# A change to a kernel

A Trainium2 kernel in raw Bass. Each change is traced through the code before it is run; then its result is given, and at the end why.

## The inputs

From the reference program:

~~~python
kernel_name = 'mk_decoder_preln_d1_seqx_r8_0d26a7'
~~~

The reference program's inputs, by name, type and shape:

~~~text
x: float32 [4, 256, 256]
ctx_1024: float32 [4, 256, 128]
L0_attn_q_w: float32 [256, 256]
L0_attn_q_b: float32 [256]
L0_attn_k_w: float32 [256, 256]
L0_attn_k_b: float32 [256]
L0_attn_v_w: float32 [256, 256]
L0_attn_v_b: float32 [256]
L0_attn_o_w: float32 [256, 256]
L0_attn_o_b: float32 [256]
L0_xattn_Wq: float32 [128, 128]
L0_xattn_bq: float32 [128]
L0_xattn_Wk: float32 [128, 128]
L0_xattn_bk: float32 [128]
L0_ffn_W1: float32 [1024, 256]
L0_ffn_W2: float32 [256, 1024]
L0_ffn_W3: float32 [1024, 256]
~~~

## The kernel

This version passes the check below. Parts that the changes do not touch are left out, as marked.

~~~python
# ... lines 1 to 8 stand in the diff
    TOK, D = x.shape
    T = TOK // P
    B = 4
    S = TOK // B
    G, TG = 2, T // 2
    N = TG * P
    K = D // P
    HD = 16
    HC = P // HD
    H = w1T.shape[1]
    J = H // P
    LN_EPS, Z_EPS = 1e-5, 1e-6
    RSQRT_SEED = 0x5F3759DF
# ... lines 22 to 24 left out
    ctx = ExitStack()
    with ctx:
        def sb(name, shape, dt=f32):
            return ctx.enter_context(nc.sbuf_tensor(name, shape, dt))
        def sem(name):
            return ctx.enter_context(nc.semaphore(name))
        res = sb("res", [P, T, D])
        ln = sb("ln", [P, T, D])
# ... lines 33 to 37 left out
        kvs = sb("kvs", [P, T, 2 * K, KVW])
        ctx_sb = sb("ctx_sb", [P, TOK])
        ek = ctx_sb[:, :].rearrange("p (t c) -> p t c", c=D)
        wqkv = [sb("wqkv_hi", [P, K, 3 * D], f32r), sb("wqkv_lo", [P, K, 3 * D], f32r)]
        wqkv_raw = kvs[:, :, :, :].rearrange("p t c w -> p (t c w)")[:, 0:K * 3 * D].rearrange(
            "p (k n) -> p k n", k=K)
        wo = sb("wo", [P, K, D])
        wxq = sb("wxq", [P, 2, P])
        xqk = sb("xqk", [P, B, 2, S])
        att = xqk
        attT = sb("attT", [P, B, K, S])
        w13_raw = sb("w13_raw", [P, 2, H])
        w13 = [sb("w13_hi", [P, 2, K, H], f32r), sb("w13_lo", [P, 2, K, H], f32r)]
        w2a = sb("w2a", [P, J, D])
        w2b = sb("w2b", [P, J, D])
        w2s = [sb("w2s_hi", [P, 2, D], f32r), sb("w2s_lo", [P, 2, D], f32r)]
        w2 = [sb("w2_hi", [P, J, D], f32r), sb("w2_lo", [P, J, D], f32r)]
        kvx = sb("kvx", [P, B, K, P + HC])
# ... lines 56 to 77 stand in the diff
        zs = sb("zs", [P, K, HC])
        rz = sb("rz", [P, K, HC])
        bank = [ctx.enter_context(nc.psum_tensor(f"bank{i}", [P, 512], f32)) for i in range(8)]
        ring_at = {"wide": 0, "up": 0, "late": 0}
        RINGS = {"wide": (0, 1, 2, 3, 4, 5, 6, 7), "up": (0, 1, 2), "late": (3, 4, 5)}
        ACC = (6, 7)
        where = {}
        before = {}
        last_in = [None] * 8
        def place(unit, ring):
            b = RINGS[ring][ring_at[ring] % len(RINGS[ring])] if isinstance(ring, str) else ring
# ... lines 89 to 101 stand in the diff
        xqk_done = sem("xqk_done")
        max_done = sem("max_done")
        exp_done = sem("exp_done")
        att_done = sem("att_done")
# ... lines 106 to 114 left out
        attn_done = sem("attn_done")
        aT_done = sem("aT_done")
        xob_done = sem("xob_done")
        x1_done = sem("x1_done")
        x2_done = sem("x2_done")
        ready = sem("ready")
        wqkv_hi = sem("wqkv_hi_done")
        wqkv_lo = sem("wqkv_lo_done")
# ... lines 123 to 129 left out
        silu_done = sem("silu_done")
        hid_done = sem("hid_done")
        hid_hi = sem("hid_hi_done")
        hid_lo = sem("hid_lo_done")
        out_done = sem("out_done")
        stored = sem("stored")
        def emptied(unit):
            kind, n = unit
# ... lines 138 to 151 stand in the diff
            for j in range(J):
                place(("gate", g * J + j), "up")
# ... lines 154 to 160 stand in the diff
        def _(sp):
            def load(name, dst, src):
                sp.dma_start(dst, src).then_inc(loaded[name], 16)
# ... lines 164 to 172 stand in the diff
                for k in range(K):
                    n = 2 * i + k
                    if n >= 2:
                        sp.wait_ge(w13_lo, n - 1)
                        sp.wait_ge(w13_hi, n - 1)
                    load(f"{m}{k}", w13_raw[:, n % 2, :], w[k * P:(k + 1) * P, :])
            ot = tiles(out)
            for n in range(2 * G):
                sp.wait_ge(out_done, n + 1)
                sp.dma_start(ot[:, 2 * n:2 * n + 2, :], res[:, 2 * n:2 * n + 2, :]).then_inc(stored, 16)
# ... lines 183 to 195 stand in the diff
                nc.gpsimd.tensor_tensor(half, half, ob[:, :].unsqueeze(1).to_broadcast([P, TG, D]),
                                        ALU.add).then_inc(xob_done, 1)
            residual_bias(0)
            pool.wait_ge(loaded["w2"], 16)
            src, dst = w2a, w2b
            for s, step in enumerate((1, 2, 4)):
# ... lines 202 to 205 left out
                nc.gpsimd.tensor_tensor(o[:, :, 0, :], a[:, :, 0, :], a[:, :, 1, :], ALU.add).then_inc(fly, 1)
# ... lines 207 to 209 left out
                    residual_bias(1)
            for n in range(4):
                pool.wait_ge(w2s_hi, n + 1)
                if n:
                    pool.wait_ge(mm["w2h"], n)
                nc.gpsimd.tensor_tensor(w2s[1][:, :, :], w2b[:, 2 * n:2 * n + 2, :], w2s[0][:, :, :],
                                        ALU.subtract).then_inc(w2s_lo, 1)
                if n in (0, 2):
                    for m in (n, n + 1):
                        pool.wait_ge(loaded[("w10", "w11", "w30", "w31")[m]], 16)
                        pool.wait_ge(w13_hi, m + 1)
                        nc.gpsimd.tensor_tensor(w13[1][:, m // 2, m % 2, :], w13_raw[:, m % 2, :],
                                                w13[0][:, m // 2, m % 2, :], ALU.subtract).then_inc(w13_lo, 1)
            for i in range(G * J):
                pool.wait_ge(hid_done, i + 1)
                pool.wait_ge(hid_hi, i + 1)
                if i >= 3:
                    pool.wait_ge(mm["down"], i - 2)
                nc.gpsimd.tensor_tensor(hs[1][:, i % 3, :], hid[:, i % 2, :], hs[0][:, i % 3, :],
                                        ALU.subtract).then_inc(hid_lo, 1)
        @block.scalar
# ... lines 231 to 258 stand in the diff
                                     ACT.Identity, bias=xqb[:, which:which + 1]).then_inc(xqk_done, 1)
            def softmax_exp(b):
                act.wait_ge(max_done, b + 1)
                for i in range(2):
                    last = nc.scalar.activation(att[:, b, i, :], bank[where["energy", b]][:, i * S:(i + 1) * S],
                                                ACT.Exp, bias=nmx[:, b, i:i + 1], accum_out=sums[:, b, i:i + 1])
                last.then_inc(exp_done, 1)
            def turn_hi(layer, n):
                act.wait_ge(mm[f"lnT{layer}"], n + 1)
                copy(lnT[0][:, n // 2, n % 2, :], bank[where[f"lnT{layer}", n]][:, :], turned_hi[layer])
# ... lines 269 to 274 stand in the diff
            def turn_att(b):
                act.wait_ge(mm["attT"], b + 1)
                copy(attT[:, b, :, :].rearrange("p k s -> p (k s)"), bank[where["attT", b]][:, :], attT_done)
# ... lines 278 to 284 stand in the diff
                g, m = n // 2, n % 2
                src = bank[where["q", n]][:, :]
                nc.scalar.activation(eq[:, m, :], src, ACT.Relu, scale=-1.0, bias=qbn[:, m:m + 1]).then_inc(q_clamped, 1)
                nc.scalar.activation(qp[:, g, m, :], src, ACT.Identity, bias=qb1[:, m:m + 1])
                act.wait_ge(q_clamped, n + 1)
                nc.scalar.activation(eq[:, m, :], eq[:, m, :], ACT.Exp, scale=-1.0).then_inc(q_exp, 1)
            def k_part(t):
                act.wait_ge(kv_done, t + 1)
                if t >= TG:
                    act.wait_ge(k_done, t - TG + 1)
                e = ek[:, t % TG, :]
                nc.scalar.activation(e.rearrange("p (k c) -> p k c", k=K), kvs[:, t, 0:K, 0:P],
                                     ACT.Relu, scale=-1.0, bias=one[:, 0:1]).then_inc(k_clamped, 1)
                act.wait_ge(k_clamped, t + 1)
                nc.scalar.activation(e, e, ACT.Exp, scale=-1.0).then_inc(k_exp, 1)
            def split_w13(m):
                act.wait_ge(loaded[("w10", "w11", "w30", "w31")[m]], 16)
                copy(w13[0][:, m // 2, m % 2, :], w13_raw[:, m % 2, :], w13_hi)
            def split_w2(n):
                act.wait_ge(fly, 6)
                if n:
                    act.wait_ge(mm["w2h"], n)
                    act.wait_ge(w2s_lo, n)
                copy(w2s[0][:, :, :], w2b[:, 2 * n:2 * n + 2, :], w2s_hi)
            def turned_w2(n):
                act.wait_ge(mm["w2h"], n + 1)
                nc.scalar.activation(w2[0][:, 2 * n:2 * n + 2, :].rearrange("p j d -> p (j d)"),
                                     bank[where["w2h", n]][:, :], ACT.Copy, scale=HAD_SCALE).then_inc(w2_hi, 1)
            def silu(i):
                act.wait_ge(mm["gate"], i + 1)
                if i >= 2:
                    act.wait_ge(hid_done, i - 1)
                nc.scalar.activation(gated[:, i % 2, :], bank[where["gate", i]][:, :], ACT.Silu).then_inc(silu_done, 1)
            def hidden_hi(i):
                act.wait_ge(hid_done, i + 1)
# ... lines 320 to 329 stand in the diff
            softmax_exp(1)
            q_parts(0)
# ... lines 332 to 376 stand in the diff
        def _(dve):
            links = [0]
            def link(ins):
                links[0] += 1
# ... lines 381 to 420 stand in the diff
                nc.vector.tensor_tensor(lnT[1][:, n // 2, n % 2, :], bank[where[f"lnT{layer}", n]][:, :],
                                        lnT[0][:, n // 2, n % 2, :].bitcast(f32),
                                        ALU.subtract).then_inc(turned_lo[layer], 1)
            def row_max(b):
                dve.wait_ge(mm["energy"], b + 1)
                nc.vector.reduce_max(nmx[:, b, :], bank[where["energy", b]][:, :].rearrange("p (i s) -> p i s", i=2),
                                     AX.X, negate=True).then_inc(max_done, 1)
            def softmax_norm(b):
                dve.wait_ge(exp_done, b + 1)
                link(nc.vector.reciprocal(rsum[:, b, :], sums[:, b, :]))
                settle()
                for i in range(2):
                    last = nc.vector.tensor_scalar(att[:, b, i, :], att[:, b, i, :], rsum[:, b, i:i + 1], None, ALU.mult)
                last.then_inc(att_done, 1)
# ... lines 435 to 438 left out
            def kv_bias(t):
                dve.wait_ge(mm["kv"], t + 1)
                nc.vector.tensor_tensor(kvs[:, t, :, 0:P], bank[where["kv", t]][:, :].rearrange("p (c w) -> p c w", w=P),
                                        kvb[:, :].rearrange("p (c w) -> p c w", w=P), ALU.add).then_inc(kv_done, 1)
            def k_elu(t):
                dve.wait_ge(k_exp, t + 1)
                k1 = kvs[:, t, 0:K, 0:P]
                nc.vector.tensor_tensor(k1, ek[:, t % TG, :].rearrange("p (k c) -> p k c", k=K), k1,
                                        ALU.max).then_inc(k_done, 1)
            def kv_blocks(b):
                dve.wait_ge(mm["kvm"], b + 1)
                src = bank[where["kvm", b]][:, 0:K * KVW].rearrange("p (k w) -> p k w", k=K)
                nc.vector.tensor_tensor(kvx[:, b, :, 0:P], src[:, :, 0:P],
                                        headmask.unsqueeze(1).to_broadcast([P, K, P]), ALU.mult)
                nc.vector.tensor_tensor(kvx[:, b, :, P:P + HC], src[:, :, P:P + 1].to_broadcast([P, K, HC]),
                                        headcols.unsqueeze(1).to_broadcast([P, K, HC]), ALU.mult).then_inc(kvx_done, 1)
            def attn_rows(t):
                dve.wait_ge(mm["attn"], t + 1)
                src = bank[where["attn", t]][:, 0:K * (P + HC)].rearrange("p (k w) -> p k w", k=K)
                link(nc.vector.tensor_scalar(zs[:, :, :], src[:, :, P:P + HC], Z_EPS, None, ALU.add))
                settle()
                link(nc.vector.reciprocal(rz[:, :, :], zs[:, :, :]))
                settle()
                nc.vector.tensor_tensor(ln[:, t, :].rearrange("p (k h e) -> p k h e", k=K, h=HC),
                                        src[:, :, 0:P].rearrange("p k (h e) -> p k h e", h=HC),
                                        rz[:, :, :].unsqueeze(3).to_broadcast([P, K, HC, HD]),
                                        ALU.mult).then_inc(attn_done, 1)
            def add_residual(kind, n, done):
                dve.wait_ge(mm[kind], n + 1)
                two = res[:, 2 * n:2 * n + 2, :].rearrange("p t c -> p (t c)")
                nc.vector.tensor_tensor(two, bank[where[kind, n]][:, :], two, ALU.add).then_inc(done, 1)
            def w2_low(n):
                dve.wait_ge(w2_hi, n + 1)
                dve.wait_ge(mm["w2h"], n + 1)
                nc.vector.scalar_tensor_tensor(out=w2[1][:, 2 * n:2 * n + 2, :].rearrange("p j d -> p (j d)"),
                                               in0=bank[where["w2h", n]][:, :], scalar=HAD_SCALE,
                                               in1=w2[0][:, 2 * n:2 * n + 2, :].rearrange("p j d -> p (j d)").bitcast(f32),
                                               op0=ALU.mult, op1=ALU.subtract).then_inc(w2_lo, 1)
            def hidden(i):
                dve.wait_ge(silu_done, i + 1)
                dve.wait_ge(mm["lin"], i + 1)
# ... lines 480 to 482 left out
                nc.vector.tensor_tensor(hid[:, i % 2, :], bank[where["lin", i]][:, :], gated[:, i % 2, :],
                                        ALU.mult).then_inc(hid_done, 1)
            def output(n):
# ... lines 486 to 530 stand in the diff
                    k_elu(t - 1)
            k_elu(T - 1)
# ... lines 533 to 564 stand in the diff
                    output(0)
                    output(1)
            output(2)
            output(3)
        @block.tensor
        def _(pe):
            def claim(*unit):
                if before[unit] is not None:
                    pe.wait_ge(*emptied(before[unit]))
                return bank[where[unit]]
            def cross_projection(n):
                h, which = n // 2, n % 2
# ... lines 577 to 585 stand in the diff
                ps = claim("energy", b)
                pe.wait_ge(xqk_done, 2 * (b // 2) + 2)
                for i in range(2):
# ... lines 589 to 603 stand in the diff
                ps = claim("attT", b)
                pe.wait_ge(att_done, b + 1)
                for k in range(K):
                    for i in range(2):
                        last = nc.tensor.transpose(ps[:, k * S + i * P:k * S + (i + 1) * P],
                                                   att[:, b, i, k * P:(k + 1) * P], ident)
                last.then_inc(mm["attT"], 1)
            def query(n):
# ... lines 612 to 615 left out
                pe.wait_ge(wqkv_lo, 1)
                for i, (wp, xp) in enumerate(PARTS):
                    for k in range(K):
                        last = nc.tensor.matmul(ps[:, :], wqkv[wp][:, k, m * P:(m + 1) * P], lnT[xp][:, g, k, :],
                                                start=(i == 0 and k == 0), stop=(i == 2 and k == K - 1))
                last.then_inc(mm["q"], 1)
# ... lines 622 to 628 stand in the diff
                                                start=(i == 0 and k == 0), stop=(i == 2 and k == K - 1))
                last.then_inc(mm["kv"], 1)
            def key_times_value(b):
                ps = claim("kvm", b)
# ... lines 633 to 637 left out
                last.then_inc(mm["kvm"], 1)
            def attention(t):
                g, r = t // TG, t % TG
                ps = claim("attn", t)
                pe.wait_ge(q_done, 2 * g + 2)
                pe.wait_ge(kvx_done, t // 2 + 1)
                W = P + HC
# ... lines 645 to 647 left out
                last.then_inc(mm["attn"], 1)
            def rows_times(stage, n, weights):
                ps = claim(stage, n)
                for i in range(2):
                    t = 2 * (n % 2) + i
                    for k in range(K):
                        last = nc.tensor.matmul(ps[:, i * D:(i + 1) * D], colT[:, n // 2, k, t * P:(t + 1) * P],
                                                weights(k), start=(k == 0), stop=(k == K - 1))
                last.then_inc(mm[stage], 1)
            def project(g):
                pe.wait_ge(aT_done, 2 * g + 2)
                pe.wait_ge(loaded["ow"], 16)
                for n in (2 * g, 2 * g + 1):
                    rows_times("o", n, lambda k: wo[:, k, :])
            def cross(g):
                pe.wait_ge(turned2, 2 * g + 2)
                pe.wait_ge(attT_done, 2 * g + 2)
                for n in (2 * g, 2 * g + 1):
# ... lines 666 to 672 stand in the diff
                    last = nc.tensor.matmul(ps[:, :], had_r[:, :], w2s[part][:, :, :].rearrange("p j d -> p (j d)"),
                                            start=(part == 1), stop=(part == 0))
                last.then_inc(mm["w2h"], 1)
            def up(i):
# ... lines 677 to 683 left out
                for which, stage in enumerate(("gate", "lin")):
                    ps = claim(stage, i)
                    for n, (wp, xp) in enumerate(PARTS):
# ... lines 687 to 690 left out
                    last.then_inc(mm[stage], 1)
            def down(i):
                g, j = i // J, i % J
                if j == 0:
                    for n in range(2):
                        claim("acc", 2 * g + n)
# ... lines 697 to 700 left out
                for t in range(TG):
                    ps = bank[ACC[t // 2]][:, (t % 2) * D:(t % 2 + 1) * D]
                    for n, (wp, xp) in enumerate(PARTS):
                        last = nc.tensor.matmul(ps, hs[xp][:, i % 3, t * P:(t + 1) * P], w2[wp][:, j, :],
                                                start=(j == 0 and n == 0 and t % 2 == 0),
                                                stop=(j == J - 1 and n == 2 and t % 2 == 1), skip_group_check=True)
# ... lines 707 to 722 stand in the diff
            key_times_value(1)
            query(2)
            query(3)
            for t in range(TG):
# ... lines 727 to 757 stand in the diff
            down(G * J - 1)
def kernel(**inputs):
    import numpy as np
    import concourse.bacc as bacc
    from concourse.bass_utils import run_bass_kernel_spmd
    P, HD, D = 128, 16, 256
    ones = np.ones((1, 1), np.float32)
    had = ones
# ... lines 766 to 786 stand in the diff
    aps = [nc.dram_tensor(n, v.shape, mybir.dt.float32, kind="ExternalInput").ap() for n, v in arrays.items()]
    out = nc.dram_tensor("out", (a["x"].size // D, D), mybir.dt.float32, kind="ExternalOutput").ap()
    decoder_layer(nc, *aps, out)
    r = run_bass_kernel_spmd(nc, [arrays], core_ids=[0])
    return r.results[0]["out"].reshape(a["x"].shape)
~~~

## The check

Each version is built for the chip and then run in the instruction-level simulator with its race detector on. The run must end, and the outputs must be finite and agree with the reference within bounds. A version can fail by a data race, a semaphore race, a deadlock, NaN or inf, wrong values, a read of memory that it has not written, or a refusal by the build. The simulator fills memory that was never written with NaN and refuses most reads of bytes that still belong to an earlier tile.

## Change 1, to the kernel above

~~~diff
--- before.py
+++ after.py
@@ -1,8 +1,7 @@
 import concourse.bass as bass
 from concourse import mybir
 from contextlib import ExitStack
-def decoder_layer(nc, x, ctxT, q_wT, k_wT, v_wT, o_wT, xq_wT, xk_wT, w1T, w3T, w2T,
-                  q_b, xq_b, xk_b, k_b, v_b, o_b, consts, out):
+def decoder_layer(nc, x, ctxT, q_wT, kv_wT, o_wT, xqk_wT, w1T, w3T, w2T, row_bias, cols, out):
     f32, f32r, i32 = mybir.dt.float32, mybir.dt.float32r, mybir.dt.int32
     ALU, ACT, AX = mybir.AluOpType, mybir.ActivationFunctionType, mybir.AxisListType
     P = 128
@@ -56,22 +55,22 @@
         gated = qp[:, 0, :, :]
         hid = qp[:, 1, :, :]
         hs = [sb("hid_hi", [P, 3, N], f32r), sb("hid_lo", [P, 3, N], f32r)]
-        kvb = sb("kvb", [P, 2 * D])
-        ob = sb("ob", [P, D])
-        qb = sb("qb", [P, K])
+        rowb = sb("rowb", [P, 3 * D])
+        kvb, ob = rowb[:, 0:2 * D], rowb[:, 2 * D:3 * D]
         qb1 = sb("qb1", [P, K])
-        xqb = sb("xqb", [P, 2])
-        cst = sb("cst", [P, 2 * P + P + HC])
+        cst = sb("cst", [P, 3 * P + HC + K + 2])
         ident, had, headmask = cst[:, 0:P], cst[:, P:2 * P], cst[:, 2 * P:3 * P]
         headcols = cst[:, 3 * P:3 * P + HC]
+        qb, xqb = cst[:, 3 * P + HC:3 * P + HC + K], cst[:, 3 * P + HC + K:3 * P + HC + K + 2]
         had_r = sb("had_r", [P, P], f32r)
         qbn = sb("qbn", [P, K])
         one = sb("one", [P, 1])
         stats = sb("stats", [P, TG, 6])
-        mv = sb("mv", [P, TG, 2])
+        mv = sb("mv", [P, 3, T, 2])
         ve = sb("ve", [P, TG])
         nt = sb("nt", [P, TG])
-        rstd = sb("rstd", [P, TG])
+        rstd = sb("rstd", [P, 3, T])
+        shift2 = sb("shift2", [P, T])
         nmx = sb("nmx", [P, B, 2])
         sums = sb("sums", [P, B, 2])
         rsum = sb("rsum", [P, B, 2])
@@ -89,13 +88,14 @@
             if isinstance(ring, str):
                 ring_at[ring] += 1
             where[unit], before[unit], last_in[b] = b, last_in[b], unit
-        DMA_NAMES = ("x0", "x1", "consts", "ctx", "wxq", "wxk", "qw", "kw", "vw", "w2", "ow", "w10", "w11",
-                     "w30", "w31", "qb", "xqb", "xkb", "kb", "vb", "ob")
+        DMA_NAMES = ("x0", "x1", "cols", "ctx", "wxqk", "qw", "kvw", "w2", "ow", "w10", "w11", "w30", "w31", "rowb")
         loaded = {n: sem("loaded_" + n) for n in DMA_NAMES}
         mm = {n: sem("mm_" + n) for n in ("xqk", "lnT0", "lnT1", "lnT2", "energy", "q", "kv", "kvm", "attn",
                                           "aT", "attT", "o", "xm", "w2h", "gate", "lin", "down")}
         chain = sem("dve_chain")
-        normed = [sem(f"normed{i}") for i in range(3)]
+        normed = {0: sem("ln1_rows"), 2: sem("ln3_rows")}
+        scale2 = sem("ln2_scale")
+        shifted2 = sem("ln2_shifted")
         turned_hi = {0: sem("ln1T_hi"), 2: sem("ln3T_hi")}
         turned_lo = {0: sem("ln1T_lo"), 2: sem("ln3T_lo")}
         turned2 = sem("ln2T")
@@ -138,14 +138,15 @@
             return {"xqk": xqk_done, "lnT0": turned_lo[0], "lnT1": turned2, "lnT2": turned_lo[2],
                     "energy": exp_done, "q": q_exp, "kv": kv_done, "kvm": kvx_done, "attn": attn_done,
                     "aT": aT_done, "attT": attT_done, "o": x1_done, "xm": x2_done, "w2h": w2_lo,
-                    "gate": silu_done, "lin": hid_done, "acc": out_done}[kind], n + 1
-        EARLY = ([("xqk", i) for i in range(4)] + [("lnT0", 0), ("lnT0", 1), ("energy", 0), ("energy", 1),
-                 ("q", 0), ("q", 1)] + [("kv", i) for i in range(4)] + [("energy", 2), ("energy", 3)]
+                    "gate": silu_done, "lin": hid_done, "acc": out_done}[kind], 2 * n + 2 if kind == "xm" else n + 1
+        EARLY = ([("xqk", i) for i in range(4)] + [("energy", 0), ("energy", 1), ("lnT0", 0), ("lnT0", 1),
+                 ("energy", 2), ("energy", 3), ("q", 0), ("q", 1)] + [("kv", i) for i in range(4)]
                  + [("lnT0", 2), ("lnT0", 3), ("attT", 0), ("attT", 1), ("kvm", 0), ("kvm", 1), ("q", 2), ("q", 3)]
                  + [("attn", i) for i in range(4)] + [("kv", i) for i in range(4, 8)] + [("aT", 0), ("aT", 1)]
-                 + [("attT", 2), ("attT", 3), ("o", 0), ("o", 1), ("kvm", 2), ("kvm", 3)]
-                 + [("attn", i) for i in range(4, 8)] + [("lnT1", 0), ("lnT1", 1), ("w2h", 0), ("w2h", 1), ("aT", 2), ("aT", 3)]
-                 + [("xm", 0), ("xm", 1), ("o", 2), ("o", 3), ("w2h", 2), ("w2h", 3), ("lnT2", 0), ("lnT2", 1)])
+                 + [("attT", 2), ("attT", 3), ("o", 0), ("o", 1), ("kvm", 2), ("kvm", 3), ("lnT1", 0), ("lnT1", 1)]
+                 + [("attn", i) for i in range(4, 8)] + [("xm", 0), ("xm", 1), ("aT", 2), ("aT", 3)]
+                 + [("w2h", i) for i in range(4)] + [("o", 2), ("o", 3), ("lnT2", 0), ("lnT2", 1),
+                 ("lnT1", 2), ("lnT1", 3)])
         for unit in EARLY:
             place(unit, "wide")
         for g in range(G):
@@ -154,7 +155,7 @@
                 place(("lin", g * J + j), "up")
             for i in range(2):
                 place(("acc", 2 * g + i), ACC[i])
-        for unit in (("lnT1", 2), ("lnT1", 3), ("xm", 2), ("xm", 3), ("lnT2", 2), ("lnT2", 3)):
+        for unit in (("xm", 2), ("xm", 3), ("lnT2", 2), ("lnT2", 3)):
             place(unit, "late")
         block = ctx.enter_context(nc.Block())
         @block.sync
@@ -164,9 +165,8 @@
             xt = tiles(x)
             load("x0", res[:, 0:TG, :], xt[:, 0:TG, :])
             load("qw", wqkv_raw[:, :, 0:D], q_wT.rearrange("(k p) n -> p k n", p=P))
-            load("kw", wqkv_raw[:, :, D:2 * D], k_wT.rearrange("(k p) n -> p k n", p=P))
-            load("vw", wqkv_raw[:, :, 2 * D:3 * D], v_wT.rearrange("(k p) n -> p k n", p=P))
             load("x1", res[:, TG:T, :], xt[:, TG:T, :])
+            load("kvw", wqkv_raw[:, :, D:3 * D], kv_wT.rearrange("(k p) n -> p k n", p=P))
             load("w2", w2a[:, :, :], w2T.rearrange("(j p) d -> p j d", p=P))
             load("ow", wo[:, :, :], o_wT.rearrange("(k p) n -> p k n", p=P))
             for i, (m, w) in enumerate((("w1", w1T), ("w3", w3T))):
@@ -183,13 +183,12 @@
             sp.wait_ge(stored, 2 * G * 16)
         @block.gpsimd
         def _(pool):
-            for i, n in enumerate(("qw", "kw", "vw")):
+            for i, (n, s) in enumerate((("qw", slice(0, D)), ("kvw", slice(D, 3 * D)))):
                 pool.wait_ge(loaded[n], 16)
                 pool.wait_ge(wqkv_hi, i + 1)
-                s = slice(i * D, (i + 1) * D)
                 nc.gpsimd.tensor_tensor(wqkv[1][:, :, s], wqkv_raw[:, :, s], wqkv[0][:, :, s],
                                         ALU.subtract).then_inc(wqkv_lo, 1)
-            pool.wait_ge(loaded["ob"], 16)
+            pool.wait_ge(loaded["rowb"], 16)
             def residual_bias(g):
                 pool.wait_ge(normed[0], TG * (g + 1))
                 half = res[:, g * TG:(g + 1) * TG, :]
@@ -231,28 +230,20 @@
         def _(act):
             def load(name, dst, src):
                 act.dma_start(dst, src).then_inc(loaded[name], 16)
+            load("wxqk", wxq[:, :, :], xqk_wT.rearrange("c (w d) -> c w d", w=2))
             load("ctx", ctx_sb[:, :], ctxT)
-            load("wxq", wxq[:, 0, :], xq_wT)
-            load("wxk", wxq[:, 1, :], xk_wT)
-            load("xqb", xqb[:, 0:1], xq_b)
-            load("xkb", xqb[:, 1:2], xk_b)
-            load("consts", cst[:, :], consts)
-            load("qb", qb[:, :], q_b)
-            load("kb", kvb[:, 0:D], k_b.partition_broadcast(P))
-            load("vb", kvb[:, D:2 * D], v_b.partition_broadcast(P))
-            load("ob", ob[:, :], o_b.partition_broadcast(P))
+            load("cols", cst[:, :], cols)
+            load("rowb", rowb[:, :], row_bias.partition_broadcast(P))
             def copy(dst, src, done):
                 nc.scalar.activation(dst, src, ACT.Copy).then_inc(done, 1)
-            def split_qkv():
-                for i, n in enumerate(("qw", "kw", "vw")):
-                    act.wait_ge(loaded[n], 16)
-                    s = slice(i * D, (i + 1) * D)
-                    copy(wqkv[0][:, :, s], wqkv_raw[:, :, s], wqkv_hi)
+            def split_qkv(i):
+                n, part = (("qw", slice(0, D)), ("kvw", slice(D, 3 * D)))[i]
+                act.wait_ge(loaded[n], 16)
+                copy(wqkv[0][:, :, part], wqkv_raw[:, :, part], wqkv_hi)
             def cross_projection(n):
                 act.wait_ge(mm["xqk"], n + 1)
                 if n == 0:
-                    act.wait_ge(loaded["xqb"], 16)
-                    act.wait_ge(loaded["xkb"], 16)
+                    act.wait_ge(loaded["cols"], 16)
                 h, which = n // 2, n % 2
                 nc.scalar.activation(xqk[:, 2 * h:2 * h + 2, which, :],
                                      bank[where["xqk", n]][:, :].rearrange("p (b s) -> p b s", b=2),
@@ -269,6 +260,11 @@
             def turn_2(n):
                 act.wait_ge(mm["lnT1"], n + 1)
                 copy(colT[:, n // 2, n % 2, :], bank[where["lnT1", n]][:, :], turned2)
+            def shift_rows(g):
+                act.wait_ge(scale2, g + 1)
+                for t in range(g * TG, (g + 1) * TG):
+                    nc.scalar.activation(ln[:, t, :], res[:, t, :], ACT.Identity,
+                                         bias=shift2[:, t:t + 1]).then_inc(shifted2, 1)
             def turn_attn(n):
                 act.wait_ge(mm["aT"], n + 1)
                 copy(colT[:, n // 2, n % 2, :], bank[where["aT", n]][:, :], aT_done)
@@ -278,7 +274,6 @@
             def q_parts(n):
                 act.wait_ge(mm["q"], n + 1)
                 if n == 0:
-                    act.wait_ge(loaded["qb"], 16)
                     act.wait_ge(ready, 1)
                 if n >= 2:
                     act.wait_ge(q_done, n - 1)
@@ -320,10 +315,12 @@
                 if i >= 3:
                     act.wait_ge(mm["down"], i - 2)
                 copy(hs[0][:, i % 3, :], hid[:, i % 2, :], hid_hi)
-            act.wait_ge(ready, 1)
-            split_qkv()
-            for n in range(4):
-                cross_projection(n)
+            cross_projection(0)
+            cross_projection(1)
+            split_qkv(0)
+            cross_projection(2)
+            cross_projection(3)
+            split_qkv(1)
             turn_hi(0, 0)
             turn_hi(0, 1)
             softmax_exp(0)
@@ -332,45 +329,46 @@
             q_parts(1)
             for t in range(TG):
                 k_part(t)
+            softmax_exp(2)
+            softmax_exp(3)
             turn_hi(0, 2)
             turn_hi(0, 3)
-            softmax_exp(2)
-            softmax_exp(3)
             turn_att(0)
             turn_att(1)
             q_parts(2)
             q_parts(3)
             split_w13(0)
             split_w13(1)
+            turn_attn(0)
+            turn_attn(1)
             for t in range(TG, T):
                 k_part(t)
-            turn_attn(0)
-            turn_attn(1)
             turn_att(2)
             turn_att(3)
-            split_w2(0)
             turn_2(0)
             turn_2(1)
+            shift_rows(0)
+            split_w2(0)
+            turn_attn(2)
+            turn_attn(3)
             turned_w2(0)
             split_w2(1)
             turned_w2(1)
             split_w2(2)
-            turn_attn(2)
-            turn_attn(3)
-            split_w13(2)
-            split_w13(3)
             turned_w2(2)
             split_w2(3)
             turned_w2(3)
+            turn_2(2)
+            turn_2(3)
+            shift_rows(1)
+            split_w13(2)
+            split_w13(3)
             turn_hi(2, 0)
             turn_hi(2, 1)
             for i in range(G * J):
                 silu(i)
                 hidden_hi(i)
-                if i == 1:
-                    turn_2(2)
-                    turn_2(3)
-                if i == 5:
+                if i == 4:
                     turn_hi(2, 2)
                     turn_hi(2, 3)
         @block.vector
@@ -381,40 +379,56 @@
                 ins.then_inc(chain, 1)
             def settle():
                 dve.wait_ge(chain, links[0])
-            def layernorm(layer, g):
-                t0 = g * TG
-                for t in range(TG):
-                    if layer == 0 and t == 0:
+            def row_scales(layer, g):
+                own = slice(g * TG, (g + 1) * TG)
+                for t in range(g * TG, (g + 1) * TG):
+                    if layer == 0 and t % TG == 0:
                         dve.wait_ge(loaded[f"x{g}"], 16)
                     if layer == 1 and t % 2 == 0:
-                        dve.wait_ge(x1_done, 2 * g + t // 2 + 1)
-                    if layer == 2 and t % 2 == 0:
-                        dve.wait_ge(x2_done, 2 * g + t // 2 + 1)
-                    link(nc.vector.bn_stats(stats[:, t, :], res[:, t0 + t, :]))
+                        dve.wait_ge(x1_done, t // 2 + 1)
+                    if layer == 2:
+                        dve.wait_ge(x2_done, t + 1)
+                    link(nc.vector.bn_stats(stats[:, t % TG, :], res[:, t, :]))
                 settle()
-                for t in range(TG):
-                    link(nc.vector.bn_aggr(mv[:, t, :], stats[:, t, :]))
+                for t in range(g * TG, (g + 1) * TG):
+                    link(nc.vector.bn_aggr(mv[:, layer, t, :], stats[:, t % TG, :]))
                 settle()
-                link(nc.vector.tensor_scalar(ve[:, :], mv[:, :, 1], LN_EPS, None, ALU.add))
+                link(nc.vector.tensor_scalar(ve[:, :], mv[:, layer, own, 1], LN_EPS, None, ALU.add))
                 settle()
+                y = rstd[:, layer, own]
                 link(nc.vector.tensor_scalar(nt[:, :].bitcast(i32), ve[:, :].bitcast(i32), 1, None,
                                              ALU.logical_shift_right))
                 settle()
-                link(nc.vector.tensor_scalar(rstd[:, :].bitcast(i32), nt[:, :].bitcast(i32), -1, RSQRT_SEED,
+                link(nc.vector.tensor_scalar(y.bitcast(i32), nt[:, :].bitcast(i32), -1, RSQRT_SEED,
                                              ALU.mult, ALU.add))
                 settle()
                 for _ in range(3):
-                    link(nc.vector.tensor_tensor(nt[:, :], rstd[:, :], rstd[:, :], ALU.mult))
+                    link(nc.vector.tensor_tensor(nt[:, :], y, y, ALU.mult))
                     settle()
                     link(nc.vector.scalar_tensor_tensor(out=nt[:, :], in0=nt[:, :], scalar=-0.5, in1=ve[:, :],
                                                         op0=ALU.mult, op1=ALU.mult))
                     settle()
-                    link(nc.vector.scalar_tensor_tensor(out=rstd[:, :], in0=nt[:, :], scalar=1.5, in1=rstd[:, :],
+                    link(nc.vector.scalar_tensor_tensor(out=y, in0=nt[:, :], scalar=1.5, in1=y,
                                                         op0=ALU.add, op1=ALU.mult))
                     settle()
-                for t in range(TG):
-                    nc.vector.tensor_scalar(ln[:, t0 + t, :], res[:, t0 + t, :], mv[:, t, 0:1], rstd[:, t:t + 1],
+            def layernorm(layer, g):
+                row_scales(layer, g)
+                for t in range(g * TG, (g + 1) * TG):
+                    nc.vector.tensor_scalar(ln[:, t, :], res[:, t, :], mv[:, layer, t, 0:1], rstd[:, layer, t:t + 1],
                                             ALU.subtract, ALU.mult).then_inc(normed[layer], 1)
+            def scale_2(g):
+                row_scales(1, g)
+                own = slice(g * TG, (g + 1) * TG)
+                nc.vector.scalar_tensor_tensor(out=shift2[:, own], in0=mv[:, 1, own, 0], scalar=-1.0,
+                                               in1=rstd[:, 1, own], op0=ALU.mult, op1=ALU.mult).then_inc(scale2, 1)
+            def add_cross(n):
+                dve.wait_ge(mm["xm"], n + 1)
+                for i in range(2):
+                    t = 2 * n + i
+                    dve.wait_ge(shifted2, t + 1)
+                    nc.vector.scalar_tensor_tensor(out=res[:, t, :], in0=bank[where["xm", n]][:, i * D:(i + 1) * D],
+                                                   scalar=rstd[:, 1, t:t + 1], in1=ln[:, t, :],
+                                                   op0=ALU.mult, op1=ALU.add).then_inc(x2_done, 1)
             def turn_lo(layer, n):
                 dve.wait_ge(turned_hi[layer], n + 1)
                 dve.wait_ge(mm[f"lnT{layer}"], n + 1)
@@ -486,45 +500,43 @@
                 dve.wait_ge(mm["down"], J * (n // 2 + 1))
                 two = res[:, 2 * n:2 * n + 2, :].rearrange("p t c -> p (t c)")
                 nc.vector.tensor_tensor(two, bank[where["acc", n]][:, :], two, ALU.add).then_inc(out_done, 1)
-            dve.wait_ge(loaded["qb"], 16)
+            layernorm(0, 0)
+            dve.wait_ge(loaded["cols"], 16)
             link(nc.vector.memset(one[:, :], 1.0))
-            link(nc.vector.tensor_scalar(qbn[:, :], qb[:, :], -1.0, None, ALU.mult))
-            nc.vector.tensor_scalar(qb1[:, :], qb[:, :], 1.0, None, ALU.add).then_inc(ready, 1)
-            layernorm(0, 0)
-            dve.wait_ge(loaded["consts"], 16)
-            nc.vector.tensor_copy(had_r[:, :], had).then_inc(ready, 1)
-            dve.wait_ge(loaded["kb"], 16)
-            dve.wait_ge(loaded["vb"], 16)
+            link(nc.vector.tensor_copy(had_r[:, :], had))
+            link(nc.vector.tensor_scalar(qbn[:, :], qb, -1.0, None, ALU.mult))
+            nc.vector.tensor_scalar(qb1[:, :], qb, 1.0, None, ALU.add).then_inc(ready, 1)
+            dve.wait_ge(loaded["rowb"], 16)
             link(nc.vector.tensor_scalar(kvb[:, 0:D], kvb[:, 0:D], 1.0, None, ALU.add))
-            settle()
             turn_lo(0, 0)
             turn_lo(0, 1)
             row_max(0)
             row_max(1)
-            softmax_norm(0)
-            softmax_norm(1)
+            layernorm(0, 1)
+            row_max(2)
+            row_max(3)
             q_elu(0)
             q_elu(1)
-            dve.wait_ge(wqkv_lo, 3)
+            dve.wait_ge(wqkv_lo, 2)
             link(nc.vector.memset(kvs[:, :, K:2 * K, P:P + 1], 1.0))
+            settle()
             for t in range(TG):
                 kv_bias(t)
                 if t:
                     k_elu(t - 1)
             k_elu(TG - 1)
-            layernorm(0, 1)
+            softmax_norm(0)
+            softmax_norm(1)
             turn_lo(0, 2)
             turn_lo(0, 3)
-            row_max(2)
-            row_max(3)
             kv_blocks(0)
             kv_blocks(1)
             softmax_norm(2)
             softmax_norm(3)
+            for t in range(TG):
+                attn_rows(t)
             q_elu(2)
             q_elu(3)
-            for t in range(TG):
-                attn_rows(t)
             for t in range(TG, T):
                 kv_bias(t)
                 if t > TG:
@@ -533,32 +545,32 @@
             dve.wait_ge(xob_done, 1)
             add_residual("o", 0, x1_done)
             add_residual("o", 1, x1_done)
-            layernorm(1, 0)
             kv_blocks(2)
             kv_blocks(3)
+            scale_2(0)
             for t in range(TG, T):
                 attn_rows(t)
+            add_cross(0)
+            add_cross(1)
+            layernorm(2, 0)
             w2_low(0)
             w2_low(1)
-            add_residual("xm", 0, x2_done)
-            add_residual("xm", 1, x2_done)
-            layernorm(2, 0)
+            turn_lo(2, 0)
+            turn_lo(2, 1)
             dve.wait_ge(xob_done, 2)
             add_residual("o", 2, x1_done)
             add_residual("o", 3, x1_done)
             w2_low(2)
             w2_low(3)
-            turn_lo(2, 0)
-            turn_lo(2, 1)
-            layernorm(1, 1)
+            scale_2(1)
             for i in range(G * J):
                 hidden(i)
+                if i == 1:
+                    add_cross(2)
+                    add_cross(3)
                 if i == 2:
-                    add_residual("xm", 2, x2_done)
-                    add_residual("xm", 3, x2_done)
-                if i == 3:
                     layernorm(2, 1)
-                if i == 5:
+                if i == 4:
                     turn_lo(2, 2)
                     turn_lo(2, 3)
                 if i == J + 1:
@@ -577,9 +589,7 @@
                 ps = claim("xqk", n)
                 if n == 0:
                     pe.wait_ge(loaded["ctx"], 16)
-                    pe.wait_ge(loaded["wxq"], 16)
-                if n == 1:
-                    pe.wait_ge(loaded["wxk"], 16)
+                    pe.wait_ge(loaded["wxqk"], 16)
                 nc.tensor.matmul(ps[:, :], wxq[:, which, :], ctx_sb[:, h * N:(h + 1) * N],
                                  start=True, stop=True).then_inc(mm["xqk"], 1)
             def energy(b):
@@ -589,15 +599,15 @@
                     last = nc.tensor.matmul(ps[:, i * S:(i + 1) * S], xqk[:, b, 0, i * P:(i + 1) * P], xqk[:, b, 1, :],
                                             start=True, stop=True)
                 last.then_inc(mm["energy"], 1)
-            def turn_rows(stage, g, rows_done):
+            def turn_rows(stage, g, rows, rows_done, tiles_a_count=1):
                 pair = [claim(stage, 2 * g + c) for c in range(K)]
                 if stage == "lnT0" and g == 0:
-                    pe.wait_ge(loaded["consts"], 16)
+                    pe.wait_ge(loaded["cols"], 16)
                 for t in range(TG):
-                    pe.wait_ge(rows_done, g * TG + t + 1)
+                    pe.wait_ge(rows_done, (g * TG + t) // tiles_a_count + 1)
                     for c in range(K):
                         last = nc.tensor.transpose(pair[c][:, t * P:(t + 1) * P],
-                                                   ln[:, g * TG + t, c * P:(c + 1) * P], ident)
+                                                   rows[:, g * TG + t, c * P:(c + 1) * P], ident)
                         if t == TG - 1:
                             last.then_inc(mm[stage], 1)
             def turn_att(b):
@@ -622,7 +632,7 @@
             def key_value(t):
                 g, r = t // TG, t % TG
                 ps = claim("kv", t)
-                pe.wait_ge(wqkv_lo, 3)
+                pe.wait_ge(wqkv_lo, 2)
                 for i, (wp, xp) in enumerate(PARTS):
                     for k in range(K):
                         last = nc.tensor.matmul(ps[:, :], lnT[xp][:, g, k, r * P:(r + 1) * P], wqkv[wp][:, k, D:3 * D],
@@ -666,7 +676,7 @@
                     rows_times("xm", n, lambda k: attT[:, n, k, :])
             def hadamard(n):
                 ps = claim("w2h", n)
-                pe.wait_ge(ready, 2)
+                pe.wait_ge(ready, 1)
                 pe.wait_ge(w2s_hi, n + 1)
                 pe.wait_ge(w2s_lo, n + 1)
                 for part in (1, 0):
@@ -707,16 +717,16 @@
                 last.then_inc(mm["down"], 1)
             for n in range(4):
                 cross_projection(n)
-            turn_rows("lnT0", 0, normed[0])
             energy(0)
             energy(1)
+            turn_rows("lnT0", 0, ln, normed[0])
+            energy(2)
+            energy(3)
             query(0)
             query(1)
             for t in range(TG):
                 key_value(t)
-            energy(2)
-            energy(3)
-            turn_rows("lnT0", 1, normed[0])
+            turn_rows("lnT0", 1, ln, normed[0])
             turn_att(0)
             turn_att(1)
             key_times_value(0)
@@ -727,31 +737,28 @@
                 attention(t)
             for t in range(TG, T):
                 key_value(t)
-            turn_rows("aT", 0, attn_done)
+            turn_rows("aT", 0, ln, attn_done)
             turn_att(2)
             turn_att(3)
             project(0)
             key_times_value(2)
             key_times_value(3)
+            turn_rows("lnT1", 0, res, x1_done, 2)
             for t in range(TG, T):
                 attention(t)
-            turn_rows("lnT1", 0, normed[1])
-            hadamard(0)
-            hadamard(1)
-            turn_rows("aT", 1, attn_done)
             cross(0)
+            turn_rows("aT", 1, ln, attn_done)
+            for n in range(4):
+                hadamard(n)
             project(1)
-            hadamard(2)
-            hadamard(3)
-            turn_rows("lnT2", 0, normed[2])
+            turn_rows("lnT2", 0, ln, normed[2])
+            turn_rows("lnT1", 1, res, x1_done, 2)
             for i in range(G * J):
                 up(i)
-                if i == 1:
-                    turn_rows("lnT1", 1, normed[1])
-                if i == 2:
+                if i == 0:
                     cross(1)
-                if i == 5:
-                    turn_rows("lnT2", 1, normed[2])
+                if i == 4:
+                    turn_rows("lnT2", 1, ln, normed[2])
                 if i >= 2:
                     down(i - 2)
             down(G * J - 2)
@@ -766,21 +773,22 @@
     while had.shape[0] < P:
         had = np.block([[had, had], [had, -had]])
     heads = np.arange(P) // HD
-    consts = np.concatenate([
+    a = {n: np.asarray(v) for n, v in inputs.items()}
+    cols = np.concatenate([
         np.eye(P, dtype=np.float32), had.astype(np.float32),
         (heads[:, None] == heads[None, :]).astype(np.float32),
-        (heads[:, None] == np.arange(P // HD)[None, :]).astype(np.float32)], axis=1)
-    a = {n: np.asarray(v) for n, v in inputs.items()}
+        (heads[:, None] == np.arange(P // HD)[None, :]).astype(np.float32),
+        a["L0_attn_q_b"].reshape(-1, P).T, a["L0_xattn_bq"].reshape(P, 1), a["L0_xattn_bk"].reshape(P, 1)], axis=1)
     arrays = {
         "x": a["x"].reshape(-1, D),
         "ctxT": a["ctx_1024"].reshape(-1, P).T,
-        "q_wT": a["L0_attn_q_w"].T, "k_wT": a["L0_attn_k_w"].T, "v_wT": a["L0_attn_v_w"].T, "o_wT": a["L0_attn_o_w"].T,
-        "xq_wT": a["L0_xattn_Wq"].T, "xk_wT": a["L0_xattn_Wk"].T,
+        "q_wT": a["L0_attn_q_w"].T,
+        "kv_wT": np.concatenate([a["L0_attn_k_w"].T, a["L0_attn_v_w"].T], axis=1),
+        "o_wT": a["L0_attn_o_w"].T,
+        "xqk_wT": np.concatenate([a["L0_xattn_Wq"].T, a["L0_xattn_Wk"].T], axis=1),
         "w1T": a["L0_ffn_W1"].T, "w3T": a["L0_ffn_W3"].T, "w2T": a["L0_ffn_W2"].T,
-        "q_b": a["L0_attn_q_b"].reshape(-1, P).T,
-        "xq_b": a["L0_xattn_bq"].reshape(P, 1), "xk_b": a["L0_xattn_bk"].reshape(P, 1),
-        "k_b": a["L0_attn_k_b"], "v_b": a["L0_attn_v_b"], "o_b": a["L0_attn_o_b"],
-        "consts": consts,
+        "row_bias": np.concatenate([a["L0_attn_k_b"], a["L0_attn_v_b"], a["L0_attn_o_b"]]),
+        "cols": cols,
     }
     arrays = {n: np.ascontiguousarray(v) for n, v in arrays.items()}
     nc = bacc.Bacc("TRN2", target_bir_lowering=False, num_devices=1)
~~~

### Trace

1. The diff, in order.
- Signature: packed inputs `kv_wT`, `xqk_wT`, `row_bias`, `cols`.
- Buffers: `rowb` holds `kvb`/`ob`; `cst` gains `qb`, `xqb`; `mv` and `rstd` become per layer and tile; `shift2` is new.
- Semaphores: fewer DMA names; `normed[1]` gives way to `scale2` and `shifted2`; "xm" empties at `x2_done` 2n+2.
- `EARLY` and the "late" ring are reordered.
- SP: kw and vw become one load. Pool: two wqkv splits, wait on `rowb`.
- Scalar: loads, `split_qkv(i)`, `shift_rows`, and a new call order in which `split_w13(2)` and `split_w13(3)` move down.
- Vector: `row_scales`, `scale_2`, `add_cross`, new order. Tensor: `turn_rows` takes `rows`, new order. Host: packing.

2. Are the packed loads matched by waits? `cst` has 3P+HC+K+2 columns = 384+8+2+2 = 396; the host concatenates 128+128+128+8, then 2+1+1 = 396. `xqb` is read by Scalar after `loaded["cols"]`; `qb` and `had` by Vector after the same wait. `rowb` is awaited by Vector (before `kvb`) and by Pool (before `ob`), and the halves are disjoint. `wxq` is covered by `loaded["wxqk"]`. Each has its wait.

3. Do the removed waits on `ready` matter? Only `cross_projection` and the splits now precede it on Scalar, and neither uses `one`, `qbn` or `qb1`; `q_parts(0)` waits `ready` 1, before any `k_part`. `had_r` is written before the instruction that raises `ready`, on the strict FIFO Vector queue the Trainium skill describes under TensorE's queue depths. The `kvb` add is settled by the settles in `layernorm(0, 1)` before `kv_bias(0)`. The kvs memset waits `wqkv_lo` 2, so both raw halves that alias `kvs` have been read. Closed.

4. Is the layer-2 algebra right? `attT[:, n]` holds att transposed, and each softmax row sums to 1, so the contraction of a constant row gives that constant. Thus LN(x)·M = rstd·(x·M) − mean·rstd. `shift2` = −mean·rstd, `shift_rows` gives x+shift2, and `add_cross` adds rstd times the bank. Values agree up to rounding. The new Vector op has one PSUM tensor input (the bank) and one SBUF tensor input, which is legal.

5. Does `shift_rows` overwrite `ln` too early? Scalar has passed `mm["aT"]` 2 in `turn_attn(1)` before `shift_rows(0)`, and 4 before `shift_rows(1)`, so the transposes have read `ln`. It reads `res` after `scale2`, which follows the x1 additions. `add_cross` waits `shifted2` t+1 before writing `res[:, t]`, and `mm["xm"]` follows the lnT1 transposes that read `res`. Indices for `x1_done`: g=0 gives 1,1,2,2; g=1 gives 3,3,4,4. Ordered.

6. Banks: EARLY entries 0..7 are xqk0-3, energy0-1, lnT0 0-1. Entry 16 is lnT0 2 in bank 0 after energy2, needing `exp_done` 3; Scalar reaches that after `k_part(3)`, whose kv was issued earlier. Entries 40..47 are lnT1 0-1, attn4-7, xm0-1. Entries 50..53 are w2h0-3 in banks 2..5, after attn4-7. o2 and o3 take banks 6 and 7 after xm0 and xm1, needing `x2_done` 2 and 4, which is what tile-wise counting produces. lnT1 2-3 land in banks 2 and 3 after w2h0-1. Tensor issue order matches the list.

7. Early order across engines: Vector's max2/max3 needs energy 2,3, which Tensor issues before query(0). `kv0` needs `exp_done` 1, and Scalar does exp0 before q_parts(0). Vector's `softmax_norm(2)` needs `exp_done` 3, placed before Scalar's `turn_hi(0, 2)`. `q_elu(2)` needs q_exp 3, from q_parts(2), which waits only `q_done` 1. These advance.

8. Now the moved `split_w13(2)`. Who depends on it? Pool's loop, untouched by the diff, is:
`for n in range(4): pool.wait_ge(w2s_hi, n + 1) ...` then the subtract raising `w2s_lo`, and `if n in (0, 2): for m in (n, n + 1): ... pool.wait_ge(w13_hi, m + 1)`.
- n=0: `w2s_hi` 1 from `split_w2(0)`; `w2s_lo` becomes 1. m=0 and m=1 need `w13_hi` 1 and 2, both raised by the early `split_w13(0)` and `(1)`. It passes.
- n=1: needs `w2s_hi` 2 and `mm["w2h"]` 1; `w2s_lo` becomes 2.
- n=2: needs `w2s_hi` 3 and `mm["w2h"]` 2; `w2s_lo` becomes 3. Then m=2 waits `w13_hi` 3.

9. Does `w13_hi` reach 3 in time? Its only increments are in `split_w13`, which Scalar now calls in this order: `split_w2(2)`, `turned_w2(2)`, `split_w2(3)`, `turned_w2(3)`, `turn_2(2)`, `turn_2(3)`, `shift_rows(1)`, `split_w13(2)`.
`turned_w2(2)` needs `mm["w2h"]` 3; hadamard(2) needs `w2s_hi` 3 and `w2s_lo` 3, both present. `split_w2(3)` needs `mm["w2h"]` 3 and `w2s_lo` 3, present, and raises `w2s_hi` to 4. `turned_w2(3)` waits `mm["w2h"]` 4.

10. Could `mm["w2h"]` reach 4? hadamard(3) has `pe.wait_ge(w2s_lo, n + 1)` with n=3, so it needs `w2s_lo` 4. That increment is Pool's n=3 subtract, behind m=2's wait for `w13_hi` 3. Scalar cannot raise `w13_hi` past 2 until `turned_w2(3)` passes. The cycle: Pool waits Scalar (`w13_hi` 3), Scalar waits Tensor (`mm["w2h"]` 4), Tensor waits Pool (`w2s_lo` 4). In the old order `split_w13(2)` and `(3)` stood before `turned_w2(2)`, so `w13_hi` reached 4 independently. SP's w30 load needs only `w13_lo` 1 and `w13_hi` 1, so it is not the blocker and cannot help.

11. Weighing: the packing, the algebra, the bank claims and the new `res`/`ln` accesses close. The cycle of step 10 rests on fixed program order and printed waits, so it occurs on every schedule, before any store, since `out_done` comes only after the FFN. The run is expected to stop with Pool, Scalar and Tensor waiting on each other.

Verdict before the run: it deadlocks (chance of passing: 2 in 100).

### Result

The version deadlocked.

~~~text
DeadlockException: Deadlock detected!
simulate(): machine quiescent with 22 timeline(s) still parked — deadlock:
  core 0 I-113: parked on SemWait { wait: SyncWait { sync_type: semaphore, id: 162, ant_name: Some("w13_hi_done"), wait_mode: sem_ge_imm, wait_value: Some(3), wait_reg: None }, receive_overhead_ns: 35 }
  core 0 I-1297: parked on SemWait { wait: SyncWait { sync_type: semaphore, id: 166, ant_name: Some("w2s_lo_done"), wait_mode: sem_ge_imm, wait_value: Some(4), wait_reg: None }, receive_overhead_ns: 29 }
  core 0 I-329: parked on SemWait { wait: SyncWait { sync_type: semaphore, id: 127, ant_name: Some("mm_w2h"), wait_mode: sem_ge_imm, wait_value: Some(4), wait_reg: None }, receive_overhead_ns: 8 }
[cut]
~~~

## Trying a fix

Step 10 names the printed parks: `w13_hi` 3, `w2s_lo` 4, `mm["w2h"]` 4. The `split_w13` calls belong before `turned_w2(2)`. The same slip, hidden or cut: Vector's `turn_lo(2, 0)` waits Scalar's `turn_hi(2, 0)`, behind `turn_2(2)` and `shift_rows(1)`, which need Vector's later `x1_done` 3 and `scale2` 2.

~~~diff
--- before.py
+++ after.py
@@ -356,14 +356,14 @@
             turned_w2(1)
             split_w2(2)
+            split_w13(2)
+            split_w13(3)
             turned_w2(2)
             split_w2(3)
             turned_w2(3)
+            turn_hi(2, 0)
+            turn_hi(2, 1)
             turn_2(2)
             turn_2(3)
             shift_rows(1)
-            split_w13(2)
-            split_w13(3)
-            turn_hi(2, 0)
-            turn_hi(2, 1)
             for i in range(G * J):
                 silu(i)
~~~

`w13_hi` reaches 4 without `mm["w2h"]` 3 or 4, so Pool raises `w2s_lo` to 4. Then `turn_hi(2, 0)` needs only the lnT2 transposes, which Tensor issues before lnT1's second half, and Vector goes on to `x1_done` 4 and `scale2` 2. No count or space changes. The remaining risk is a left-out wait or an access race in the feed-forward loop, which the failed run never reached; its printed bank claims advance. Chance of passing: 86 in 100.

The patched version passed the check.

The pass confirms that the two moves together cure the fault; the patched version was not run on a chip. Neither move was run alone. The patch takes back the later place of `split_w13(2)` and `split_w13(3)`; between `split_w2(3)` and `turned_w2(3)` would also break the first cycle. For the second, Vector's two `turn_lo` calls could instead go below `scale_2(1)`, giving up their early place.

## Why change 1 failed

The deciding rule is from the code: each queue meets its waits in program order, and only `split_w13` raises `w13_hi`. Pool's lines also stand in the passing kernel, where `split_w13(2)` and `split_w13(3)` preceded `turned_w2(2)`.

The second cycle follows the same rule: only `turn_hi` raises `turned_hi[2]`. Before the change, Vector's `turn_lo(2, 0)` stood behind both `add_residual("o", ...)` calls of the second half, and Scalar's `turn_2(2)` ran inside the feed-forward loop, after `turn_hi(2, 0)`.

A chip would hang too; the Trainium skill's page on debugging hangs names unsatisfiable semaphore waits as a cause.

The trace in hindsight. The forecast was right. Steps 8 to 10 decided it. Step 3 is false in "Only `cross_projection` and the splits now precede it on Scalar": `turn_hi(0, 0)`, `turn_hi(0, 1)`, `softmax_exp(0)` and `softmax_exp(1)` do too; none uses `one`, `qbn` or `qb1`. Step 7 is false in "waits only `q_done` 1": `q_parts(2)` also waits for `mm["q"]` 3.

The trace missed the second cycle, between Vector's `turn_lo(2, 0)` and Scalar's `turn_hi(2, 0)`. No run showed it by itself; it follows from the printed order, and the patched version lacks it because Scalar's `turn_hi` calls now precede `turn_2(2)`.

To carry over. When a reorder puts new waits before a signalling call, or puts a wait on its semaphore ahead of other signalling calls, list every wait on that semaphore on the other engines, and follow what those queues have yet to issue behind that wait back to the waits the call now stands behind.
